# A change to a kernel

A Trainium2 kernel in raw Bass. Each change is traced through the code before it is run; then its result is given, and at the end why.

## The inputs

The reference program's inputs, by name, type and shape:

~~~text
x: float32 [8, 256, 512]
ctx_2048: float32 [8, 256, 512]
L0_xattn_ssm_kernel: float32 [32, 512]
L0_xattn_D: float32 [32]
L0_ffn_gate_w: float32 [16, 512]
L0_ffn_w_gate: float32 [16, 512, 352]
L0_ffn_w_up: float32 [16, 512, 352]
L0_ffn_w_down: float32 [16, 352, 512]
L0_ffn_sw_gate: float32 [512, 704]
L0_ffn_sw_up: float32 [512, 704]
L0_ffn_sw_down: float32 [704, 512]
~~~

## The kernel

This version passes the check below. Parts that the changes do not touch are left out, as marked.

~~~python
import concourse.bass as bass
from concourse import mybir
from contextlib import ExitStack
fp32 = mybir.dt.float32
fp32r = mybir.dt.float32r
bf16 = mybir.dt.bfloat16
int32 = mybir.dt.int32
ALU = mybir.AluOpType
ACT = mybir.ActivationFunctionType
AX = mybir.AxisListType
P = 128
PASSES = ((0, 0), (0, 1), (1, 0))
def wait(eng, sem, value):
    if not (isinstance(value, int) and value <= 0):
        eng.wait_ge(sem, value)
def xattn_moe_kernel(nc, x, ctx, taps, skip, gate_w, w_gate, w_up, w_down, sw_gate, sw_up, sw_down, out):
    B, ROWS, L = x.shape
    H = taps.shape[0]
    HD = ROWS // H
    E, _, I = w_gate.shape
# ... lines 21 to 23 left out
    LB = L // P
    GH = 4
# ... lines 26 to 28 left out
    TT = GR // TR
    GT = TT * P
    PAIRS = HD * (HD + 1) // 2
    PW = PAIRS * B
    POFF = [B * sum(HD - d for d in range(s)) for s in range(HD + 1)]
# ... lines 34 to 39 stand in the diff
    REST = SK[-1]
    UP = IS + E
    EJ = -(-I // P)
    EK = [min(P, I - j * P) for j in range(EJ)]
    HALVES = CAP // P
    NT = NG * TT
    TE = NT * E
# ... lines 47 to 53 stand in the diff
    xn_g = xn_dram.rearrange("(b g t r) l -> g t r b l", b=B, t=TT, r=TR)
    out_g = out.rearrange("b (g t r) l -> g t r b l", t=TT, r=TR)
    out_rows = out.rearrange("b r l -> (b r) l")
# ... lines 57 to 59 left out
    with es:
        def sem(name):
            return es.enter_context(nc.semaphore(name))
# ... lines 63 to 86 left out
        carrier_d = place("carrier_d", [P, 2], fp32)
# ... lines 88 to 92 left out
        xstat = place("xstat", [P, TT, 6], fp32)
        xmv = place("xmv", [P, TT, 2], fp32)
        xve = place("xve", [P, TT], fp32)
        xrs = place("xrs", [P, TT], fp32)
        xnm = place("xnm", [P, TT], fp32)
# ... lines 98 to 130 left out
        kv = place("kv", [P, 2, KB, PW], fp32)
        kv_more = []
        kvh_at = cursor[0]
        kvh = place("kvh", [P, 2, KB, PW], fp32r)
        kvl = place("kvl", [P, 2, KB, PW], fp32r)
        kvl_end = cursor[0]
        for n in range(2):
            cursor[0] = kvh_at + (2 * n + 1) * KB * PW * 4
            kv_more.append(place(f"kv_more{n}", [P, LB, PW], fp32))
        assert cursor[0] <= kvl_end
        cursor[0] = kvl_end
        toep, tlast, tstep = [], [], []
        for n in range(2):
            toep_at = cursor[0]
            toep.append(place(f"toep{n}", [P, 2, L], fp32r))
# ... lines 146 to 148 left out
        zs = place("zs", [P, PW], fp32)
# ... lines 150 to 155 left out
        pad = place("pad", [H, TW], fp32)
        skip_t = place("skip_t", [H, 1], fp32)
        steps_of = place("steps_of", [H, 2, 2 * P], fp32)
        assert cursor[0] <= prod_end
        cursor[0] = xT_at
        padhl = place("padhl", [H, 2, TW], fp32r)
# ... lines 162 to 165 left out
        stephl = place("stephl", [H, 2, 2, 2 * P], fp32r)
# ... lines 167 to 215 left out
        mb = es.enter_context(nc.psum_tensor("mb", [P, 2, 512], fp32))
        weighed = [yo, xn]
# ... lines 218 to 226 stand in the diff
        ctx_in, x_in = sem("ctx_in"), sem("x_in")
        toep_in = [sem("toep_in0"), sem("toep_in1")]
# ... lines 229 to 235 left out
        steps_hl, steps_out = sem("steps_hl"), sem("steps_out")
# ... lines 237 to 241 left out
        x_stat, x_rs, x_nrm = sem("x_stat"), sem("x_rs"), sem("x_nrm")
# ... lines 243 to 245 left out
        kv_m, kv_l = sem("kv_m"), sem("kv_l")
        kv_h = sem("kv_h")
        conv = sem("conv")
# ... lines 249 to 282 left out
        def raw_shared(piece):
            if piece == 2:
# ... lines 285 to 294 stand in the diff
        BY_HALVES = (0, 1, 2, GH, GH + 1)
        FIRST_POOL = 3
        def gu_bank(g, i):
            if isinstance(g, int) and g == NG - 1 and i in (2, 3):
                return yb[:, 2 * i - 3, :]
            return gu[:, i % 2, :]
        def by_halves(n):
            return isinstance(n, int) and n in BY_HALVES
        FIRST_HOMES = {1: ((gu, 0), (yb, 0)), 2: ((yb, 2), (gu, 0)), GH: ((gu, 0), (yb, 0)),
                       GH + 1: ((yb, 2), (yb, 0))}
        def home(n, half):
            return FIRST_HOMES.get(n, ((yb, 0), (yb, 2)))[half] if isinstance(n, int) else ((yb, 0), (yb, 2))[half]
# ... lines 307 to 313 left out
        def _(sp):
            def load_group(g, parts="cx"):
                for t in range(TT):
                    if "c" in parts:
                        sp.dma_start(c_t[:, t, :], c_g[g, t]).then_inc(ctx_in, 16)
                for t in range(TT):
                    if "x" in parts:
                        landed = x_more if isinstance(g, int) and g == 1 else x_in
                        sp.dma_start(x_t[:, bass.ds(g % 3, 1), t, :].rearrange("p s l -> p (s l)"),
                                     x_g[g, t]).then_inc(landed, 16)
            def load_toep(n, k):
                h = toep_dram[n]
                if plain(n):
                    src = bass.AP(h.tensor, h.offset, [[1, P], [TW, 2], [1, L]])
                    sp.dma_start(toep[k][:].bitcast(fp32), src).then_inc(toep_in[k], 16)
                else:
                    src = bass.AP(h.tensor, h.offset + P, [[1, P], [TW, 2], [1, L - P]])
                    sp.dma_start(tlast[k][:].bitcast(fp32), src).then_inc(toep_in[k], 16)
                    h = step_dram[n]
                    src = bass.AP(h.tensor, h.offset, [[1, P], [2 * P, 4], [1, P]])
                    sp.dma_start(tstep[k][:].rearrange("p h d c -> p (h d) c").bitcast(fp32), src)\
                        .then_inc(toep_in[k], 16)
# ... lines 336 to 342 stand in the diff
                    sp.dma_start(raw_shared(piece)[:, 0:IS], sw_gate[rows, :]).then_inc(swraw_in[piece], 16)
                    sp.dma_start(raw_shared(piece)[:, IS:2 * IS], sw_up[rows, :]).then_inc(swraw_in[piece], 16)
# ... lines 345 to 352 left out
            def store(dst_g, src, g, done, signal, count):
                for t in range(TT):
                    wait(sp, done, count + t + 1)
                    sp.dma_start(dst_g[g, t], src[:, t, :]).then_inc(signal, 16)
            def steps(g, heads, post, chunk, ahead):
                for hl in range(GH):
                    if heads:
                        n = GH * g + hl
                        if not (isinstance(n, int) and n + 2 >= H):
                            sp.wait_ge(conv, n + 1)
                            load_toep(n + 2, hl % 2)
                    if hl == 0 and post:
                        store(xn_g, xn, g - 1, t_nrm, xn_out, TT * (g - 1))
                    if hl == 0 and chunk:
                        store(out_g, yo, g - 2, dn_ok, out_out, TT * (g - 2))
                    if hl == 1 and ahead:
                        wait(sp, x1_ok, TT * g)
                        wait(sp, c_tr, TT * (g + 2))
# ... lines 371 to 380 stand in the diff
            sp.wait_ge(c_tr, TT)
            load_group(1, parts="c")
            load_shared(0)
            load_first(2)
            load_first(3)
            load_shared(1)
# ... lines 387 to 401 stand in the diff
            low_done(sp, 2)
            load_shared(LB + 1)
            sp.wait_ge(conv, 5)
            load_toep(6, 0)
            store(xn_g, xn, 0, t_nrm, xn_out, 0)
            sp.wait_ge(conv, 6)
            load_toep(7, 1)
            sp.wait_ge(x1_ok, TT)
            sp.wait_ge(c_tr, TT * 3)
            load_group(3)
            sp.wait_ge(conv, 7)
            load_toep(8, 0)
            low_done(sp, LB)
            load_shared(LB + 2)
            sp.wait_ge(conv, 8)
            load_toep(9, 1)
# ... lines 418 to 431 left out
            sp.wait_ge(conv, H)
# ... lines 433 to 457 left out
        def _(pe):
            def transposes(dst, src):
                for c in range(LB):
                    last = pe.transpose(dst[:, c * P:(c + 1) * P], src(c), ident[:])
                return last
            def free(n, half):
                if isinstance(n, int) and n < GH + 2:
# ... lines 465 to 474 left out
                elif half == 0:
                    wait(pe, d_mul, n)
            def joined(n, s):
# ... lines 478 to 481 left out
                def terms(lb, parts):
                    for i, (m, taps_of) in enumerate(parts):
                        for a, b in PASSES:
                            last = pe.matmul(yb[:, lb, 0:PW], taps_of(a), (kvh, kvl)[b][:, s, m, :],
                                             start=(i == 0 and (a, b) == PASSES[0]),
                                             stop=(i == len(parts) - 1 and (a, b) == PASSES[-1]))
                    return last
                terms(3, ((LB, block(2)),)).then_inc(z_mm, 1)
                terms(0, ((0, block(0)),))
                terms(1, ((0, block(1)), (1, block(0))))
# ... lines 492 to 498 stand in the diff
                        pe.wait_ge(kv0_m, 2)
                    else:
# ... lines 501 to 513 stand in the diff
                for lb in range(LB):
# ... lines 515 to 531 stand in the diff
                    for i, (m, a, b) in enumerate(steps):
                        d = (LB - 1 - lb + m) * P
                        rhs = (kvh, kvl)[b]
                        last = pe.matmul(bank[:, at, 0:PW], toep[s][:, a, d:d + P], rhs[:, s, m, :],
                                         start=(i == 0), stop=(i == len(steps) - 1))
                last.then_inc(conv, 1)
# ... lines 538 to 543 left out
            def prep_q(g):
                wait(pe, lg_ok, g - 1)
                for t in range(TT):
                    pe.wait_ge(x_nrm, TT * g + t + 1)
                    pe.wait_ge(k_ev, TT * g + t + 1)
                    transposes(mb[:, t, :], lambda c: xq[:, t, (LB - 1 - c) * P:(LB - c) * P]).then_inc(q_tr, 1)
            def mixed_out(g, nq, tiles=range(TT)):
                for t in tiles:
                    wait(pe, q_ev, TT * nq + t + 1)
                    pe.wait_ge(d_sum, GH * g + (t + 1) * GH // TT)
                    last = transposes(mb[:, t, :], lambda c: oT[:, LB - 1 - c, t * P:(t + 1) * P])
                    last.then_inc(o_tr, 1)
# ... lines 556 to 560 left out
            def router_waits(g):
                pe.wait_ge(lgT_ok, g + 1)
                pe.wait_ge(n_l, TT * g + TT)
                if not isinstance(g, int) or g < NG - 1:
                    pe.wait_ge(k_ev, TT * g + TT * 2)
            def router(g):
                at = SK[-1]
                for t in range(TT):
                    last = pe.transpose(mb[:, 1, t * E:(t + 1) * E], lgT[at:at + E, t * P:(t + 1) * P],
                                        ident[at:at + E, at:at + E])
                last.then_inc(lg_tr, 1)
            def gate_up(g, i, parts=range(2)):
                j = ORDER[i]
                bank = gu_bank(g, i)
                if isinstance(g, int) and g == 0 and i == 0:
# ... lines 576 to 582 left out
                elif isinstance(g, int) and g == NG - 1:
# ... lines 584 to 592 left out
                for u in parts:
                    m = SK[j] + (E if j == SJ - 1 and u == 0 else 0)
                    for c in range(LB):
                        for a, b in PASSES:
                            col = u * UP + j * P
                            last = pe.matmul(bank[0:m, u * GT:(u + 1) * GT], sw[:, c, a, col:col + m],
                                             xT[:, c, b, :], start=(c == 0 and (a, b) == PASSES[0]),
                                             stop=(c == LB - 1 and (a, b) == PASSES[-1]))
                if 1 in parts:
                    last.then_inc(gu_mm, 1)
            def down(g, tiles=range(TT), chunks=range(-1, SJ - 1)):
                last_chunk = isinstance(g, int) and g == NG - 1
                sums = mb if last_chunk else gu
                later_chunk = isinstance(g, int) and g == NG - 2
                if isinstance(g, int) and g == 0:
# ... lines 608 to 637 left out
            def steps(g, prep, post, chunk):
                if chunk:
                    convolve(GH * g, 0)
                    mixed_out(g - 1, g)
                    down(g - 2)
# ... lines 643 to 650 stand in the diff
                if post:
                    gate_up(g - 1, 0)
                    gate_up(g - 1, 1)
                convolve(GH * g + 2, 2)
# ... lines 655 to 659 left out
                if prep and chunk:
                    prep_q(g + 1)
                if not prep:
                    mixed_out(g, g, [0])
                convolve(GH * g + 3, 3)
                if post:
                    gate_up(g - 1, 4)
                if prep and not chunk:
                    prep_q(g + 1)
                if post:
                    gate_up(g - 1, 5)
            def idle_products(count):
                for _ in range(count):
                    pe.matmul(gu[:, 1, 0:P], ident[:], ident[:], start=True, stop=True)
# ... lines 674 to 681 stand in the diff
            pe.wait_ge(k_ev, 2 * TT)
            for c in range(LB):
                last = pe.transpose(mb[:, 0, c * E:(c + 1) * E], gate_rows[:, c * P:(c + 1) * P], ident[0:E, 0:E])
            last.then_inc(gate_t, 1)
            convolve(2, 2)
            convolve(3, 3)
            pe.wait_ge(gate_h, 1)
            pe.wait_ge(gate_l, 1)
            prep_q(1)
# ... lines 691 to 696 left out
            mixed_out(NG - 1, NG - 1, [1])
# ... lines 698 to 724 left out
            def rows_t(e, k):
                pe.wait_ge(rows_in[k], 16 * HALVES * ((e - k) // 2) + 16 * HALVES if isinstance(e, int)
                           else e * (8 * HALVES) + (16 - 8 * k) * HALVES)
                if isinstance(e, int) and e == 0:
# ... lines 729 to 733 left out
            def expert_gu(e, k, j):
# ... lines 735 to 740 left out
                if isinstance(e, int) and e == 0 and j == TT:
# ... lines 742 to 817 left out
        def _(act):
            def split_shared(piece):
                if piece < LB:
                    act.wait_ge(swraw_in[piece], 32)
                    raw = raw_shared(piece)
                    act.activation(sw[:, piece, 0, 0:IS], raw[:, 0:IS], ACT.Copy)
                    act.activation(sw[:, piece, 0, UP:UP + IS], raw[:, IS:2 * IS], ACT.Copy).then_inc(sw_h, 1)
                else:
                    act.wait_ge(sd_in[(piece - LB) % 2], 32 * ((piece - LB) // 2 + 1)
                                + (16 if piece == SW_PIECES - 1 else 0))
                    for h in range(2):
                        j = 2 * (piece - LB) + h
                        m = SK[j] if j < SJ - 1 else 2 * REST
                        last = act.activation(sd[0:m, j, 0, :], raw_down(piece)[0:m, h, :], ACT.Copy)
                    last.then_inc(sw_h, 1)
            def norm(dst, src, t, rs, nb, signal):
                act.activation(dst, src, ACT.Identity, bias=nb[:, t:t + 1], scale=rs[:, t:t + 1]).then_inc(signal, 1)
# ... lines 835 to 847 left out
            def evacuate(dst, g, arrived, signal, free, free_at):
                for t in range(TT):
# ... lines 850 to 852 left out
                    act.activation(tile, mb[:, t, :].rearrange("p (c w) -> p c w", c=LB), ACT.Copy).then_inc(signal, 1)
            def round_kv(n, s):
                act.wait_ge(kv_m, n)
                if isinstance(n, int) and n == GH + 1:
                    act.wait_ge(conv, n - 2)
                elif not whole(n - 2):
                    act.wait_ge(conv, n - 1)
                nb = LB if plain(n) else KB
                act.activation(kvh[:, s, 0:nb, :], kv[:, s, 0:nb, :], ACT.Copy).then_inc(kv_h, 1)
            def copy_z(n):
                if not plain(n):
                    act.wait_ge(z_mm, n - (PLAIN - 1))
                    act.activation(zs[:], yb[:, 3, 0:PW], ACT.Copy).then_inc(z_cp, 1)
            def keep_logits(g):
# ... lines 867 to 869 left out
                act.activation(lgT[m:m + E, :], gu[m:m + E, 0, 0:GT], ACT.Copy).then_inc(lgT_ok, 1)
            def silu(g, i):
# ... lines 872 to 875 left out
                if i == 0 and not (isinstance(g, int) and g == NG - 1):
                    keep_logits(g)
            def round_mid(g, i):
# ... lines 879 to 882 left out
                act.activation(midh[0:m, j, :], mid[0:m, i % 2, :], ACT.Copy).then_inc(mid_h, 1)
            def round_tokens(g):
                for t in range(TT):
                    act.wait_ge(n_tr, TT * g + t + 1)
                    wait(act, gu_mm, SJ * g)
                    act.activation(xT[:, :, 0, t * P:(t + 1) * P], mb[:, t, :].rearrange("p (c k) -> p c k", c=LB),
                                   ACT.Copy).then_inc(n_h, 1)
            def keep_scores(g):
                act.wait_ge(lg_tr, g + 1)
                act.activation(logits[:, bass.ds(g, 1), :].rearrange("p a e -> p (a e)"), mb[:, 1, 0:TT * E],
                               ACT.Copy).then_inc(lg_ok, 1)
# ... lines 894 to 900 left out
            def first_steps():
                split_shared(LB)
                norm_tokens(0)
                act.wait_ge(taps_out, 16)
                act.wait_ge(steps_out, 16)
                round_tokens(0)
                round_kv(GH + 2, 0)
# ... lines 908 to 911 left out
                round_kv(GH + 3, 1)
# ... lines 913 to 917 left out
                round_kv(GH + 4, 0)
# ... lines 919 to 922 left out
                round_kv(GH + 5, 1)
            def steps(g, prep):
                round_kv(GH * g + 2, 0)
# ... lines 926 to 930 left out
                round_kv(GH * g + 3, 1)
# ... lines 932 to 937 left out
                if prep:
                    round_kv(GH * g + 4, 0)
# ... lines 940 to 947 left out
                if prep:
                    round_kv(GH * g + 5, 1)
# ... lines 950 to 954 left out
            act.dma_start(tap_rows[:], taps).then_inc(taps_in, 16)
            act.dma_start(skip_t[:], skip.rearrange("(h a) -> h a", a=1)).then_inc(skip_in, 16)
# ... lines 957 to 965 stand in the diff
            evacuate(kT, 1, c_tr, k_ev, kv_m, 0)
            split_shared(0)
            act.wait_ge(gate_t, 1)
            act.activation(sw[:, :, 0, IS:UP], mb[:, 0, 0:LB * E].rearrange("p (c e) -> p c e", c=LB),
                           ACT.Copy).then_inc(gate_h, 1)
# ... lines 971 to 977 stand in the diff
            first_steps()
            steps(2, True)
# ... lines 980 to 992 left out
            act.activation(tot_b[:].rearrange("p (e n) -> p e n", n=NT),
                           run_b[:].rearrange("p (e n) -> p e n", n=NT)[:, :, NT - 1:NT].broadcast_to([P, E, NT]),
                           ACT.Copy).then_inc(rt_tot, 1)
            def split_w(e, k, c):
                act.wait_ge(raw_in[k], 32 * ((e - k) // 2) + 32 if isinstance(e, int) else e * 16 + (32 - 16 * k))
                wait(act, e_mm, EJ * e - EJ)
                act.activation(ew[k][:, c, 0, :], raw_w[k][:, c, :], ACT.Copy).then_inc(ew_h, 1)
            def split_d(e, k):
                act.wait_ge(rawd_in[k], 32 * ((e - k) // 2) + 32 if isinstance(e, int) else e * 16 + (32 - 16 * k))
                wait(act, e_dn, HALVES * e - HALVES)
                act.activation(ed[k][:, 0:2, 0, :], raw_d[k][:, 0:2, :], ACT.Copy)
                act.activation(ed[k][0:EK[2], 2, 0, :], raw_d[k][0:EK[2], 2, :], ACT.Copy).then_inc(ed_h, 1)
            def weigh(e, k):
                if isinstance(e, int) and e == 0:
# ... lines 1007 to 1009 left out
                for h in range(HALVES):
                    act.wait_ge(e_dn, HALVES * e + h + 1)
                    wait(act, added, 16 * HALVES * (e - 1))
                    act.activation(weighed[k][:, h, :], mb[:, h, :], ACT.Copy, scale=slot_wts[:, e, h:h + 1]).then_inc(e_ok, 1)
            def round_rows(e, k):
                for h in range(HALVES):
                    act.wait_ge(g_tr, HALVES * e + h + 1)
                    wait(act, e_mm, EJ * e - EJ)
                    act.activation(xgT[k][:, :, 0, h * P:(h + 1) * P],
                                   yb[:, h, :].rearrange("p (c n) -> p c n", c=LB), ACT.Copy).then_inc(g_h, 1)
# ... lines 1020 to 1024 left out
            def e_round(e, k, j):
# ... lines 1026 to 1028 left out
                act.activation(midh[0:m, EJ * k + j, :], mid[0:m, s, :], ACT.Copy).then_inc(e_midh, 1)
# ... lines 1030 to 1070 left out
        def _(pool):
# ... lines 1072 to 1080 left out
            pool.memset(pad[:], 0.0).then_inc(pad_ok, 1)
# ... lines 1082 to 1096 left out
            def inverse_x(g):
                inverse(xrs, xnb, xve, xnm, x_pow, x_stat, g + 1, x_nrm, x_rs)
            def inverse_t(g):
                inverse(trs, tnb, tve, tnm, t_pow, t_stat, g + 1, t_nrm, t_rs)
            def pairs(n, g, hl):
                s = hl % 2
# ... lines 1103 to 1111 stand in the diff
                    w = (HD - d) * B
                    last = pool.tensor_tensor(to[:, :, POFF[d]:POFF[d] + w], src[:, :, 0:w],
                                              src[:, :, d * B:HD * B], ALU.mult)
                if plain(n):
                    last.then_inc(kv_m, 1)
                else:
                    last.then_inc(kv_p, 1)
# ... lines 1119 to 1125 stand in the diff
                    pool.wait_ge(conv, n - 1)
                pool.wait_ge(kv_m, n)
                nb = LB if plain(n) else KB
                pool.tensor_tensor(kvl[:, s, 0:nb, :], kv[:, s, 0:nb, :], kvh[:, s, 0:nb, :].bitcast(fp32), ALU.subtract)\
                    .then_inc(kv_l, 1)
            def low_mid(g, i):
# ... lines 1132 to 1135 left out
                pool.tensor_tensor(midl[0:m, j, :], mid[0:m, i % 2, :], midh[0:m, j, :].bitcast(fp32), ALU.subtract)\
                    .then_inc(mid_l, 1)
            def low_rest(g):
                pool.wait_ge(mid_h, SJ * g + 1)
                pool.tensor_tensor(midh[REST:2 * REST, SJ - 1, :], mid[0:REST, 0, :],
                                   midh[0:REST, SJ - 1, :].bitcast(fp32), ALU.subtract).then_inc(rest_l, 1)
            def split_shared(piece):
                pool.wait_ge(sw_h, piece + 1)
                if piece == LB:
                    pool.tensor_tensor(sd[:, 0:2, 1, :], raw_down(piece), sd[:, 0:2, 0, :].bitcast(fp32),
                                       ALU.subtract).then_inc(sw_lp, 1)
                    return
                for to, at in ((0, 0), (UP, IS)):
                    last = pool.tensor_tensor(sw[:, piece, 1, to:to + IS], raw_shared(piece)[:, at:at + IS],
                                              sw[:, piece, 0, to:to + IS].bitcast(fp32), ALU.subtract)
                last.then_inc(sw_lp, 1)
            def first_steps():
                inverse_t(0)
                split_shared(3)
                pairs(GH + 2, 1, 2)
                low_kv(GH + 2, 0)
# ... lines 1157 to 1163 stand in the diff
                pairs(GH + 4, 2, 0)
                low_mid(0, 2)
                inverse_x(2)
                low_mid(0, 3)
                low_kv(GH + 4, 0)
# ... lines 1169 to 1171 left out
                low_kv(GH + 5, 1)
            def steps(g, prep, rest=True):
# ... lines 1174 to 1178 left out
                low_kv(GH * g + 2, 0)
                pairs(GH * g + 3, g, 3)
                low_kv(GH * g + 3, 1)
# ... lines 1182 to 1184 left out
                if prep:
                    inverse_x(g + 1)
                    low_kv(GH * g + 4, 0)
                    pairs(GH * g + 5, g + 1, 1)
                low_mid(g - 1, 2)
# ... lines 1190 to 1203 stand in the diff
                    inverse_x(0)
                w = (HD - d) * B
                last = pool.tensor_tensor(kv[:, 0, 0:LB, POFF[d]:POFF[d] + w], kT[:, 0, :, 0:w],
# ... lines 1207 to 1210 left out
            pairs(3, 0, 3)
            pairs(GH, 1, 0)
# ... lines 1213 to 1219 stand in the diff
            first_steps()
            steps(2, True, False)
# ... lines 1222 to 1227 left out
            parts = [0]
            def weights(i):
# ... lines 1230 to 1232 left out
                def step(ins):
                    parts[0] += 1
                    ins.then_inc(rt_step, 1)
                    pool.wait_ge(rt_step, parts[0])
# ... lines 1237 to 1240 left out
                step(pool.tensor_tensor(left, w, part(3), ALU.subtract))
                step(pool.tensor_copy(part(4), left))
                step(pool.tensor_tensor(w, left, part(4), ALU.subtract))
# ... lines 1244 to 1254 left out
            def scatter(e, k):
                wait(pool, added, 16 * HALVES * e)
                if isinstance(e, int) and e == 0:
# ... lines 1258 to 1272 left out
            pool.wait_ge(conv, H)
# ... lines 1274 to 1290 left out
        def _(dve):
            links = [0]
            def link(ins):
                links[0] += 1
                ins.then_inc(chain, 1)
                dve.wait_ge(chain, links[0])
            def split_shared(piece):
                dve.wait_ge(sw_h, piece + 1)
                if piece < LB:
                    for to, at in ((0, 0), (UP, IS)):
                        last = dve.tensor_tensor(sw[:, piece, 1, to:to + IS], raw_shared(piece)[:, at:at + IS],
                                                 sw[:, piece, 0, to:to + IS].bitcast(fp32), ALU.subtract)
                    last.then_inc(sw_l, 1)
                else:
                    for h in range(2):
                        j = 2 * (piece - LB) + h
                        m = SK[j] if j < SJ - 1 else 2 * REST
                        last = dve.tensor_tensor(sd[0:m, j, 1, :], raw_down(piece)[0:m, h, :],
                                                 sd[0:m, j, 0, :].bitcast(fp32), ALU.subtract)
                    last.then_inc(sw_l, 1)
            def stats(tile, st, mv, ve, nm, signal, tiles=range(TT)):
                for t in tiles:
                    dve.bn_stats(st[:, t, :], tile(t))
                if TT - 1 not in tiles:
                    return
                dve.drain()
                for t in range(TT):
                    dve.bn_aggr(mv[:, t, :], st[:, t, :])
                dve.drain()
                dve.tensor_scalar(nm[:], mv[:, :, 0:1].rearrange("p t a -> p (t a)"), -1.0, None, ALU.mult)
                dve.tensor_scalar(ve[:], mv[:, :, 1:2].rearrange("p t a -> p (t a)"), EPS, None, ALU.add)\
                    .then_inc(signal, 1)
            def x_tile(g, t):
# ... lines 1324 to 1344 stand in the diff
                else:
                    dve.wait_ge(conv, n + 1)
                dve.wait_ge(q_ev, TT * g + TT)
                wait(dve, d_sum, n)
                if not plain(n):
                    dve.wait_ge(z_ok, n - (PLAIN - 1))
                q = qT[:, bass.ds(g % 2, 1), :, hl * HD * B:(hl + 1) * HD * B].rearrange("p s c w -> p (s c) w")
                def blocks(lo, hi, bank=yb, at=0):
                    for d in range(HD):
                        w = (HD - d) * B
                        pair = bank[:, at:at + hi - lo, POFF[d]:POFF[d] + w].rearrange("p c (a u) -> p c a u", u=2)
                        first = q[:, lo:hi, 0:w].rearrange("p c (a u) -> p c a u", u=2)
                        second = q[:, lo:hi, d * B:HD * B].rearrange("p c (a u) -> p c a u", u=2)
                        last = dve.tensor_tensor(prod[:, lo:hi, d * B // 2:HD * B // 2, d, :], pair, first, ALU.mult)
                        if d:
                            last = dve.tensor_tensor(prod[:, lo:hi, 0:w // 2, HD - d, :], pair, second, ALU.mult)
                    return last
                if by_halves(n) and n == GH:
                    blocks(LB // 2, LB, *home(n, 1)).then_inc(d_half, 1)
# ... lines 1364 to 1369 stand in the diff
                    blocks(0, LB).then_inc(d_mul, 1)
            def add_up(n, g, hl):
                dve.wait_ge(d_mul, n + 1)
                wait(dve, o_tr, TT * g)
                dve.tensor_reduce(oT[:, :, hl * HD * B:(hl + 1) * HD * B].rearrange("p c (a u) -> p c a u", u=2),
                                  prod[:].rearrange("p c a i u -> p c a u i"), AX.X, ALU.add)\
                    .then_inc(d_sum, 1)
            def add_x(g, tiles=range(TT)):
                if isinstance(g, int) and g == 0:
                    low_done(dve, 2)
                if isinstance(g, int) and g == 1:
                    low_done(dve, LB + 1)
                for t in tiles:
                    dve.wait_ge(o_tr, TT * g + t + 1)
                    wait(dve, dn_ok, TT * (g - 1))
                    dve.tensor_tensor(x1_tile(g, t), mb[:, t, ::-1], x_tile(g, t), ALU.add).then_inc(x1_ok, 1)
                dve.wait_ge(x1_ok, TT * g + tiles[-1] + 1)
                wait(dve, t_rs, g)
                dve.tensor_copy(carrier_d[:, 0:1], carrier_d[:, 1:2])
                stats(lambda t: x1_tile(g, t), tstat, tmv, tve, tnm, t_stat, tiles)
            def low_tokens(g):
                for t in range(TT):
# ... lines 1392 to 1394 left out
                    dve.tensor_tensor(xT[:, :, 1, cols], mb[:, t, :].rearrange("p (c n) -> p c n", c=LB),
                                      xT[:, :, 0, cols].bitcast(fp32), ALU.subtract).then_inc(n_l, 1)
            def middle(g, i):
# ... lines 1398 to 1400 left out
                last_group = isinstance(g, int) and g == NG - 1
# ... lines 1402 to 1408 left out
            def low_rest(g):
                dve.wait_ge(mid_h, SJ * g + 1)
                wait(dve, dn_mm, TT * g)
                dve.tensor_tensor(midh[REST:2 * REST, SJ - 1, :], mid[0:REST, 0, :],
                                  midh[0:REST, SJ - 1, :].bitcast(fp32), ALU.subtract).then_inc(rest_l, 1)
            def low_mid(g, i):
# ... lines 1415 to 1417 left out
                dve.tensor_tensor(midl[:, j, :], mid[:, i % 2, :], midh[:, j, :].bitcast(fp32), ALU.subtract)\
                    .then_inc(last_l, 1)
            def chunk_sum(g, tiles=range(TT)):
                for t in tiles:
                    dve.wait_ge(dn_mm, TT * g + t + 1)
                    wait(dve, out_out, 16 * TT * g)
                    sums = mb if isinstance(g, int) and g == NG - 1 else gu
                    dve.tensor_tensor(yo[:, t, :], sums[:, t, :], x1_tile(g, t), ALU.add).then_inc(dn_ok, 1)
            def scores(i):
                tiles = ROUND[i]
                dve.wait_ge(lg_ok, tiles.stop // TT)
                src = logits[:].rearrange("p g (t e) -> p (g t) e", e=E)[:, tiles, :]
                link(dve.tensor_reduce(r_max[:, tiles], src, AX.X, ALU.max))
                dve.tensor_tensor(rep[:, tiles, 0:E], src,
                                  r_max[:, tiles].unsqueeze(2).broadcast_to([P, width(tiles), E]),
                                  ALU.subtract).then_inc(rt, 1)
# ... lines 1434 to 1440 left out
            def slot_columns():
# ... lines 1442 to 1444 left out
                link(dve.memset(col(2), 1.0))
                link(dve.memset(reset[:].rearrange("p (e n) -> p e n", n=NT)[:, :, 0:1], 0.0))
            def find(i):
# ... lines 1448 to 1451 left out
                link(last)
            def choose(i):
                tiles = ROUND[i]
                dve.tensor_reduce(r_sum[:, tiles], top8[:, tiles, 0:TOPK], AX.X, ALU.add)
                link(dve.memset(top8[:, tiles, TOPK:8], -1.0))
                for t in range(tiles.start, tiles.stop):
                    last = dve.match_replace(rep[:, t, :], top8[:, t, :], scp[:, t, :], -2.0)
                link(last)
                link(dve.tensor_tensor(by_tile(chosen_b, tiles), rep[:, tiles, 0:E], scp[:, tiles, 0:E],
                                       ALU.not_equal))
            def rates(i):
                tiles = ROUND[i]
                link(dve.tensor_reduce(r_all[:, tiles], scp[:, tiles, 0:E], AX.X, ALU.add))
                link(dve.scalar_tensor_tensor(out=r_sum[:, tiles], in0=r_all[:, tiles], scalar=1e-20,
# ... lines 1466 to 1470 left out
            def rank_of(first, last):
                cols = slice(first * NT, last * NT)
                dve.wait_ge(rt_mm, 1)
                link(dve.scalar_tensor_tensor(out=rank[:, cols], in0=yb[:, 0, cols], scalar=1.0, in1=chosen_b[:, cols],
                                              op0=ALU.add, op1=ALU.mult))
            def places(first, last):
                cols = slice(first * NT, last * NT)
                link(dve.tensor_scalar(upper[:, cols], rank[:, cols], float(P + 1), None, ALU.is_ge))
                dve.scalar_tensor_tensor(out=rank_in[:, cols], in0=upper[:, cols], scalar=-float(P), in1=rank[:, cols],
                                         op0=ALU.mult, op1=ALU.add)
                dve.scalar_tensor_tensor(out=in_half[:, 0, cols], in0=rank[:, cols], scalar=1.0, in1=upper[:, cols],
                                         op0=ALU.is_ge, op1=ALU.subtract)
                link(dve.scalar_tensor_tensor(out=in_half[:, 1, cols], in0=rank[:, cols], scalar=float(CAP),
# ... lines 1484 to 1491 left out
            def head(n, g, hl):
                multiply(n, g, hl)
                add_up(n, g, hl)
            def gate_low():
                dve.wait_ge(gate_h, 1)
                dve.tensor_tensor(sw[:, :, 1, IS:UP], mb[:, 0, 0:LB * E].rearrange("p (c e) -> p c e", c=LB),
                                  sw[:, :, 0, IS:UP].bitcast(fp32), ALU.subtract).then_inc(gate_l, 1)
            def first_steps():
                add_x(0, [0])
                add_x(0, [1])
                multiply(GH, 1, 0)
                low_tokens(0)
                add_up(GH, 1, 0)
                multiply(GH + 1, 1, 1)
                middle(0, 0)
                add_up(GH + 1, 1, 1)
                middle(0, 1)
                multiply(GH + 2, 1, 2)
                middle(0, 2)
                add_up(GH + 2, 1, 2)
                prep_stats(2)
                middle(0, 3)
                multiply(GH + 3, 1, 3)
                middle(0, 4)
                add_up(GH + 3, 1, 3)
# ... lines 1517 to 1519 left out
            def steps(g, prep):
# ... lines 1521 to 1523 left out
                multiply(GH * g, g, 0)
                chunk_sum(g - 2, [0])
                add_up(GH * g, g, 0)
                chunk_sum(g - 2, [1])
                low_tokens(g - 1)
                for hl in range(1, GH):
                    multiply(GH * g + hl, g, hl)
                    middle(g - 1, 2 * hl - 2)
                    add_up(GH * g + hl, g, hl)
                    if hl == 1:
                        low_rest(g - 1)
                    middle(g - 1, 2 * hl - 1)
                    if hl == 1:
                        if prep:
                            prep_stats(g + 1)
# ... lines 1539 to 1541 left out
                    if hl == 2 and not prep:
                        add_x(g, [0])
            dve.memset(carrier_d[:], 0.0)
            dve.wait_ge(consts, N_INDEX)
            dve.tensor_scalar(row_i[:, 1:2], row_i[:, 0:1], B - 1, None, ALU.bitwise_and)
            link(dve.tensor_scalar(row_i[:, 2:3], row_i[:, 0:1], B.bit_length() - 1, None, ALU.logical_shift_right))
            link(dve.tensor_copy(row_f[:], row_i[:]))
            dve.tensor_scalar(later_row[:], col_i[:], row_f[:, 0:1], None, ALU.is_gt)
            dve.tensor_scalar(earlier_b[:], colmod_i[:], row_f[:, 1:2], None, ALU.is_gt)
            link(dve.tensor_scalar(same_b[:], colmod_i[:], row_f[:, 1:2], None, ALU.is_equal))
            dve.tensor_scalar(iota_c[:], col_i[:], 1.0, None, ALU.add)
            link(dve.tensor_tensor(before_in_b[:], same_b[:], later_row[:], ALU.mult))
            link(dve.tensor_tensor(own_b[:], before_in_b[:], same_b[:], ALU.subtract))
            dve.wait_ge(taps_in, 16)
            dve.wait_ge(pad_ok, 1)
            link(dve.tensor_copy(pad[:, 0:L], tap_rows[:, ::-1]))
            dve.wait_ge(skip_in, 16)
            dve.tensor_tensor(pad[:, L - 1:L], pad[:, L - 1:L], skip_t[:], ALU.add).then_inc(pad_whole, 1)
            dve.wait_ge(pad_whole, 1)
            link(dve.tensor_copy(padhl[:, 0, :], pad[:]))
            dve.tensor_tensor(padhl[:, 1, :], pad[:], padhl[:, 0, :].bitcast(fp32), ALU.subtract).then_inc(taps_hl, 1)
            prep_stats(0)
            dve.wait_ge(k_ev, 1)
            for d in range(FIRST_POOL):
                w = (HD - d) * B
# ... lines 1567 to 1576 stand in the diff
            head(3, 0, 3)
            first_steps()
            steps(2, True)
# ... lines 1580 to 1609 left out
            def low_w(e, k, c):
                dve.wait_ge(ew_h, LB * e + c + 1)
                wait(dve, e_mm, EJ * e - EJ)
                dve.tensor_tensor(ew[k][:, c, 1, :], raw_w[k][:, c, :], ew[k][:, c, 0, :].bitcast(fp32),
                                  ALU.subtract).then_inc(ew_l, 1)
            def low_rows(e, k):
                for h in range(HALVES):
# ... lines 1617 to 1619 left out
                    dve.tensor_tensor(xgT[k][:, :, 1, cols], yb[:, h, :].rearrange("p (c n) -> p c n", c=LB),
                                      xgT[k][:, :, 0, cols].bitcast(fp32), ALU.subtract).then_inc(g_l, 1)
# ... lines 1622 to 1628 left out
            def e_low(e, k, j):
# ... lines 1630 to 1632 left out
                dve.tensor_tensor(midl[0:m, EJ * k + j, :], mid[0:m, s, :],
                                   midh[0:m, EJ * k + j, :].bitcast(fp32), ALU.subtract).then_inc(e_midl, 1)
            def low_d(e, k):
                dve.wait_ge(ed_h, e + 1)
                wait(dve, e_dn, HALVES * e - HALVES)
                dve.tensor_tensor(ed[k][:, 0:2, 1, :], raw_d[k][:, 0:2, :], ed[k][:, 0:2, 0, :].bitcast(fp32),
                                   ALU.subtract)
                dve.tensor_tensor(ed[k][0:EK[2], 2, 1, :], raw_d[k][0:EK[2], 2, :],
                                   ed[k][0:EK[2], 2, 0, :].bitcast(fp32), ALU.subtract).then_inc(ed_l, 1)
# ... lines 1642 to 1715 left out
def kernel(**inputs):
# ... lines 1717 to 1722 left out
    for name in _INS:
        a = _np.ascontiguousarray(inputs[name])
        arrays[f"in_{name}_dram"] = a
        args.append(nc.dram_tensor(f"in_{name}_dram", a.shape, _mybir.dt.from_np(a.dtype), kind="ExternalInput").ap())
    for i, (shape, dtype) in enumerate(_OUTS):
        dt = _mybir.dt.from_np(_np.dtype(dtype))
        args.append(nc.dram_tensor(f"out_{i}_dram", shape, dt, kind="ExternalOutput").ap())
# ... lines 1730 to 1733 left out
~~~

## The check

Each version is built for the chip and then run in the instruction-level simulator with its race detector on. The run must end, and the outputs must be finite and agree with the reference within bounds. A version can fail by a data race, a semaphore race, a deadlock, NaN or inf, wrong values, a read of memory that it has not written, or a refusal by the build. The simulator fills memory that was never written with NaN and refuses most reads of bytes that still belong to an earlier tile.

## Change 1, to the kernel above

~~~diff
--- before.py
+++ after.py
@@ -34,6 +34,7 @@
     TW = P + L
     KB = LB + 1
     PLAIN = 3 * GH
+    WHOLE = GH + 1
     SJ = -(-IS // P)
     SK = [min(P, IS - j * P) for j in range(SJ)]
     ORDER = [SJ - 1] + list(range(SJ - 1))
@@ -47,7 +48,7 @@
     FAR = float(1 << 20)
     toep_dram = nc.dram_tensor("toeplitz_taps", [H, 2, TW], fp32).ap()
     step_dram = nc.dram_tensor("tap_steps", [H, 4, 2 * P], fp32).ap()
-    first_dram = nc.dram_tensor("first_taps", [GH, TW], fp32).ap()
+    first_dram = nc.dram_tensor("first_taps", [WHOLE, TW], fp32).ap()
     xn_dram = nc.dram_tensor("normalised_tokens", [T, L], fp32).ap()
     x_g = x.rearrange("b (g t r) l -> g t r b l", t=TT, r=TR)
     c_g = ctx.rearrange("b (g t r) l -> g t r b l", t=TT, r=TR)
@@ -218,9 +219,8 @@
         egu = [gu[:, 0, :], gu[:, 1, :], yb[:, 3, :]]
         taps_in, taps_out = sem("taps_in"), sem("taps_out")
         skip_in, x_more = sem("skip_in"), sem("x_more")
-        steps_d, steps_h = sem("steps_d"), sem("steps_h")
         pad_whole, first_out = sem("pad_whole"), sem("first_out")
-        first_in = [sem(f"first_in{n}") for n in range(GH)]
+        first_in = [sem(f"first_in{n}") for n in range(WHOLE)]
         gate_in = sem("gate_in")
         swraw_in = [sem(f"swraw_in{piece}") for piece in range(LB)]
         sd_in = [sem("sd_in0"), sem("sd_in1")]
@@ -285,10 +285,10 @@
                 return x1[:].rearrange("p a t l -> p (a t l)")[:, 0:2 * IS]
             return sw_raw[:, piece % 2 if piece < 2 else 0, :]
         def whole(n):
-            return isinstance(n, int) and n < GH
+            return isinstance(n, int) and n < WHOLE
         def whole_kv(n):
-            if n < 2:
-                return kv[:, n, 0:LB, :]
+            if n < 2 or n == GH:
+                return kv[:, n % 2, 0:LB, :]
             return kv_more[n - 2][:]
         def plain(n):
             return isinstance(n, int) and n < PLAIN
@@ -336,7 +336,7 @@
             def load_first(n):
                 h = first_dram[n]
                 src = bass.AP(h.tensor, h.offset, [[1, P], [1, L]])
-                sp.dma_start(toep[n % 2][:, n // 2, :].bitcast(fp32), src).then_inc(first_in[n], 16)
+                sp.dma_start(toep[n % 2][:, n // 2 % 2, :].bitcast(fp32), src).then_inc(first_in[n], 16)
             def load_shared(piece):
                 if piece < LB:
                     rows = slice(piece * P, (piece + 1) * P)
@@ -371,10 +371,10 @@
                         load_group(g + 2)
             load_group(0, parts="c")
             load_group(0, parts="x")
-            load_group(1, parts="x")
             sp.dma_start(gate_rows[:], gate_w).then_inc(gate_in, 16)
             sp.wait_ge(first_out, 16)
             load_first(0)
+            load_group(1, parts="x")
             load_first(1)
             sp.wait_ge(taps_hl, 1)
             sp.dma_start(toep_dram, padhl[:].bitcast(fp32)).then_inc(taps_out, 16)
@@ -387,15 +387,15 @@
             load_shared(2)
             sp.wait_ge(steps_hl, 1)
             sp.dma_start(step_dram, stephl[:].rearrange("n h d c -> n (h d) c").bitcast(fp32)).then_inc(steps_out, 16)
-            sp.wait_ge(conv, 3)
-            sp.wait_ge(taps_out, 16)
-            load_toep(4, 0)
+            sp.wait_ge(conv, 1)
+            load_first(GH)
             sp.wait_ge(sw_h, 1)
             low_done(sp, 0)
             load_shared(3)
             sp.wait_ge(c_tr, TT * 2)
             load_group(2)
             sp.wait_ge(conv, 4)
+            sp.wait_ge(taps_out, 16)
             load_toep(5, 1)
             load_shared(LB)
             sp.wait_ge(sw_h, 3)
@@ -492,7 +492,7 @@
                 terms(2, ((1, step(1)), (2, block(0))))
                 pe.wait_ge(z_cp, n - (PLAIN - 1))
                 terms(3, ((0, step(0)), (2, block(1)), (3, block(0)))).then_inc(conv, 1)
-            def convolve(n, hl, between=None, at_block=LB // 2):
+            def convolve(n, hl, between=None):
                 s = hl % 2
                 if whole(n):
                     if n == 0:
@@ -501,13 +501,14 @@
                         pe.wait_ge(kv_m, n)
                     pe.wait_ge(first_in[n], 16)
                 else:
-                    pe.wait_ge(kv_h, n + 1 - GH)
-                    pe.wait_ge(kv_l, n + 1 - GH)
+                    pe.wait_ge(kv_h, n + 1 - WHOLE)
+                    pe.wait_ge(kv_l, n + 1 - WHOLE)
                     if plain(n):
-                        pe.wait_ge(toep_in[s], 16 * ((n - GH - s) // 2 + 1))
+                        pe.wait_ge(toep_in[s], 16 * ((n - GH - s) // 2 + s))
                     else:
-                        pe.wait_ge(toep_in[s], 16 * n - (16 * s + 8 * PLAIN + 8 * GH - 32))
+                        pe.wait_ge(toep_in[s], 16 * n - (8 * PLAIN + 8 * GH - 16))
                 free(n, 0)
+                turns = between if isinstance(between, dict) else {LB // 2: between} if between else {}
                 if not plain(n):
                     joined(n, s)
                     return
@@ -515,17 +516,16 @@
                     if lb == LB // 2:
                         if by_halves(n):
                             last.then_inc(conv_half, 1)
-                        if between and at_block == LB // 2:
-                            between()
+                    if lb in turns:
+                        turns[lb]()
+                    if lb == LB // 2:
                         free(n, 1)
-                    elif between and lb == at_block:
-                        between()
                     bank, at = home(n, lb // 2)
                     at += lb % 2
                     if whole(n):
                         for m in range(lb + 1):
                             d = (LB - 1 - lb + m) * P
-                            last = pe.matmul(bank[:, at, 0:PW], toep[s][:, n // 2, d:d + P].bitcast(fp32),
+                            last = pe.matmul(bank[:, at, 0:PW], toep[s][:, n // 2 % 2, d:d + P].bitcast(fp32),
                                              whole_kv(n)[:, m, :], start=(m == 0), stop=(m == lb))
                         continue
                     steps = [(m, a, b) for m in range(lb + 1) for a, b in PASSES]
@@ -643,8 +643,8 @@
                     normalised(g - 1)
                     convolve(GH * g + 1, 1)
                 else:
-                    convolve(GH * g, 0, lambda: mixed_out(g - 1, g, [0]))
-                    mixed_out(g - 1, g, [1])
+                    convolve(GH * g, 0, {LB // 2: lambda: mixed_out(g - 1, g, [0]),
+                                         LB - 1: lambda: mixed_out(g - 1, g, [1])})
                     convolve(GH * g + 1, 1, lambda: normalised(g - 1))
                 if prep:
                     prep_ctx(g + 1)
@@ -674,8 +674,8 @@
             pe.wait_ge(consts, N_IDENT)
             idle_products(5)
             prep_ctx(0)
-            idle_products(16)
-            convolve(0, 0, lambda: prep_q(0), 1)
+            idle_products(17)
+            convolve(0, 0, {1: lambda: prep_q(0)})
             prep_ctx(1)
             convolve(1, 1)
             pe.wait_ge(gate_in, 16)
@@ -957,9 +957,7 @@
             act.wait_ge(consts, N_HALF)
             act.activation(ready[:], half_neg[:, 0:1], ACT.Copy)
             act.wait_ge(pad_whole, 1)
-            act.dma_start(first_dram, pad[0:GH, :]).then_inc(first_out, 16)
-            act.wait_ge(steps_d, 2)
-            act.activation(stephl[:, 0, :, :], steps_of[:], ACT.Copy).then_inc(steps_h, 1)
+            act.dma_start(first_dram, pad[0:WHOLE, :]).then_inc(first_out, 16)
             evacuate(kT, 0, c_tr, k_ev, c_tr, 0)
             norm_q(0)
             evacuate(qT, 0, q_tr, q_ev, q_tr, 0)
@@ -971,7 +969,6 @@
             split_shared(1)
             split_shared(2)
             norm_q(1)
-            round_kv(GH, 0)
             round_kv(GH + 1, 1)
             evacuate(qT, 1, q_tr, q_ev, d_mul, 0)
             split_shared(3)
@@ -1103,9 +1100,11 @@
                 pool.wait_ge(k_ev, TT * g + TT)
                 if isinstance(n, int) and GH <= n < GH + 2:
                     pool.wait_ge(conv, n - GH + 1)
+                elif isinstance(n, int) and n == GH + 2:
+                    pool.wait_ge(conv, n - 1)
                 elif not whole(n):
-                    pool.wait_ge(kv_h, n - 1 - GH)
-                    pool.wait_ge(kv_l, n - 1 - GH)
+                    pool.wait_ge(kv_h, n - 1 - WHOLE)
+                    pool.wait_ge(kv_l, n - 1 - WHOLE)
                 to = whole_kv(n) if whole(n) else kv[:, s, 0:LB, :]
                 src = kT[:, bass.ds(g % 2, 1), :, hl * HD * B:(hl + 1) * HD * B].rearrange("p s c w -> p (s c) w")
                 for d in range(HD):
@@ -1119,7 +1118,7 @@
                     pool.wait_ge(kv_p, n - (PLAIN - 1))
                     pool.tensor_tensor(kv[:, s, LB, :], kv[:, s, 0, :], kv[:, s, 1, :], ALU.add).then_inc(kv_m, 1)
             def low_kv(n, s):
-                pool.wait_ge(kv_h, n + 1 - GH)
+                pool.wait_ge(kv_h, n + 1 - WHOLE)
                 if isinstance(n, int) and n == GH + 1:
                     pool.wait_ge(conv, n - 1)
                 elif not whole(n - 2):
@@ -1157,7 +1156,7 @@
                 pairs(GH + 3, 1, 3)
                 split_shared(LB)
                 low_kv(GH + 3, 1)
-                pool.wait_ge(kv_l, GH)
+                pool.wait_ge(kv_l, 2 * GH - WHOLE)
                 low_rest(0)
                 pool.wait_ge(rest_l, 1)
                 low_mid(0, 1)
@@ -1190,14 +1189,6 @@
                 low_mid(g - 1, 3)
                 if prep:
                     low_kv(GH * g + 5, 1)
-            pool.wait_ge(pad_whole, 1)
-            pool.tensor_tensor(steps_of[:, 0, :], pad[:, 0:2 * P], pad[:, P:3 * P], ALU.subtract).then_inc(steps_d, 1)
-            pool.tensor_tensor(steps_of[:, 1, :], pad[:, 2 * P:4 * P], pad[:, P:3 * P], ALU.subtract)\
-                .then_inc(steps_d, 1)
-            pool.wait_ge(steps_d, 2)
-            pool.wait_ge(steps_h, 1)
-            pool.tensor_tensor(stephl[:, 1, :, :], steps_of[:], stephl[:, 0, :, :].bitcast(fp32), ALU.subtract)\
-                .then_inc(steps_hl, 1)
             pool.wait_ge(k_ev, 1)
             for d in range(FIRST_POOL, HD):
                 if d == HD - 2:
@@ -1213,7 +1204,6 @@
             inverse_x(1)
             pairs(GH + 1, 1, 1)
             split_shared(0)
-            low_kv(GH, 0)
             split_shared(2)
             low_kv(GH + 1, 1)
             split_shared(1)
@@ -1324,21 +1314,22 @@
                 return x_t[:, bass.ds(g % 3, 1), t, :].rearrange("p s l -> p (s l)")
             def x1_tile(g, t):
                 return x1[:, bass.ds(g % 2, 1), t, :].rearrange("p s l -> p (s l)")
-            def prep_stats(g):
+            def prep_stats(g, tiles=range(TT)):
                 if isinstance(g, int) and g == 1:
                     dve.wait_ge(x_more, 32)
                 else:
                     dve.wait_ge(x_in, 32 * g if not isinstance(g, int) or g else 32)
                 wait(dve, x_rs, g)
-                dve.tensor_copy(carrier_d[:, 0:1], carrier_d[:, 1:2])
-                stats(lambda t: x_tile(g, t), xstat, xmv, xve, xnm, x_stat)
+                if 0 in tiles:
+                    dve.tensor_copy(carrier_d[:, 0:1], carrier_d[:, 1:2])
+                stats(lambda t: x_tile(g, t), xstat, xmv, xve, xnm, x_stat, tiles)
             def join(n):
                 if not plain(n):
                     dve.wait_ge(conv, n + 1)
                     dve.wait_ge(z_cp, n - (PLAIN - 1))
                     both = yb[:, 2:LB, 0:PW]
                     dve.tensor_tensor(both, both, zs[:].unsqueeze(1).broadcast_to([P, 2, PW]), ALU.add).then_inc(z_ok, 1)
-            def multiply(n, g, hl):
+            def multiply(n, g, hl, between=None):
                 join(n)
                 if by_halves(n) and n != GH:
                     dve.wait_ge(conv_half, BY_HALVES.index(n) + 1)
@@ -1364,6 +1355,8 @@
                     blocks(0, LB // 2, *home(n, 0)).then_inc(d_mul, 1)
                 elif by_halves(n):
                     blocks(0, LB // 2, *home(n, 0)).then_inc(d_half, 1)
+                    if between:
+                        between()
                     dve.wait_ge(conv, n + 1)
                     blocks(LB // 2, LB, *home(n, 1)).then_inc(d_mul, 1)
                 else:
@@ -1567,10 +1560,16 @@
                 last = dve.tensor_tensor(kv[:, 0, 0:LB, POFF[d]:POFF[d] + w], kT[:, 0, :, 0:w],
                                          kT[:, 0, :, d * B:HD * B], ALU.mult)
             last.then_inc(kv0_m, 1)
-            prep_stats(1)
+            dve.tensor_tensor(steps_of[:, 0, :], pad[:, 0:2 * P], pad[:, P:3 * P], ALU.subtract)
+            link(dve.tensor_tensor(steps_of[:, 1, :], pad[:, 2 * P:4 * P], pad[:, P:3 * P], ALU.subtract))
+            link(dve.tensor_copy(stephl[:, 0, :, :], steps_of[:]))
+            dve.tensor_tensor(stephl[:, 1, :, :], steps_of[:], stephl[:, 0, :, :].bitcast(fp32), ALU.subtract)\
+                .then_inc(steps_hl, 1)
             dve.wait_ge(steps_hl, 1)
             dve.wait_ge(first_out, 16)
-            head(0, 0, 0)
+            prep_stats(1, [0])
+            multiply(0, 0, 0, lambda: prep_stats(1, [1]))
+            add_up(0, 0, 0)
             head(1, 0, 1)
             gate_low()
             head(2, 0, 2)
~~~

### Trace

1. The diff, in order.
 - `WHOLE = 5`; `first_dram` and `first_in` grow to five; `steps_d` and `steps_h` go.
 - `whole` covers n = 4; `whole_kv(4)` is `kv[:, 0]`.
 - `load_first` indexes `n // 2 % 2`; SP moves the group-1 x load and replaces `load_toep(4, 0)` by `load_first(4)`.
 - `convolve`: kv and `toep_in` counts, and a dict of turns; `mixed_out(..., [1])` moves before block 3; 17 idle products.
 - ACT: five rows stored to `first_dram`; `stephl` rounding and `round_kv(4)` removed.
 - Pool: waits in `pairs` and `low_kv`, the `kv_l` constant, the step arithmetic and `low_kv(4)` removed.
 - DVE: takes the step arithmetic; `prep_stats(1)` is split around half of `multiply(0)`.

2. `toep_in` counts. Is a load miscounted now that head 4 posts to `first_in[4]`? `toep_in[0]` receives heads 6, 8, 10, and `toep_in[1]` receives 5, 7, 9, 11, 16 each. The wait `16 * ((n - GH - s) // 2 + s)` gives n=5: 16; n=6: 16; n=7: 32; n=10: 48; n=11: 64. Each equals the loads through its own head. From n = 12 each load posts 32: slot 0 reaches 48 + 32 = 80, slot 1 reaches 64 + 32 = 96. The new form 16n - (96 + 32 - 16) = 16n - 112 gives n=12: 80; n=13: 96; n=14: 112. All match.

3. `kv_h` and `kv_l` counts. The first `round_kv` and `low_kv` are now for head 5, so after head n the count is n - 4. `n + 1 - WHOLE` gives 1 for head 5 and 3 for head 7. `pool.wait_ge(kv_l, 2 * GH - WHOLE)` is 3, which is heads 5, 6, 7. `pairs(7)` waits `kv_h` and `kv_l` at 7 - 1 - 5 = 1, so head 5's split of `kv` slot 1 is complete; for n = 8 it is 2, head 6. `kv_m` still rises once per `pairs`, so `round_kv(5)` at 5 is right.

4. Can `pairs(6)` overwrite `kv[:, 0]` while PE reads it for head 4? Head 4 is read raw by `whole_kv(4)`. The new branch waits `conv` at 5, posted by head 4's last matmul. `pairs(4)` itself waits `conv` 1, so head 0 is finished with that slot. PE waits `kv_m` 4 before head 4. Both directions are ordered.

5. The overlay of `kv_more` on `kvh` and `kvl`. In units of KB*PW*4 bytes, `kv_more0` starts at 1 (`kvh` slot 1) and `kv_more1` at 3 (`kvl` slot 1). `round_kv(5)` waits `conv` 3 (head 2 done), `low_kv(5)` waits `conv` 4 (head 3 done). `round_kv(6, 0)` now skips its conv wait because `whole(4)` holds. Does anything read `kvh` slot 0 before? Head 4 no longer does, and heads 0 to 3 use `kv` or slot 1's bytes. `round_kv(7)` sees n - 2 = 5, not whole, and waits `conv` 6. Closed.

6. `toep[0]` for head 4. `load_first(4)` writes half 4 // 2 % 2 = 0 after `conv` 1; head 0 used that half and head 2 uses half 1. PE waits `first_in[4]` at 16. `first_dram` row 4 exists through `pad[0:WHOLE, :]`, and SP waited `first_out` earlier. `load_toep(6, 0)` overwrites both halves only after `conv` 5. `load_toep(5, 1)` keeps `conv` 4 and regains `taps_out`. Later loads follow on SP in program order.

7. The step arithmetic on DVE. The two `tensor_tensor` reads use `pad`, whose last writer is DVE, already awaited at `pad_whole`. L = P*LB covers the column slices up to 4P inside TW. The second write is linked; VectorE is strict FIFO by the Trainium skill's PSUM page, so the linked second completion also covers the first. The copy to `stephl[:, 0]` is linked before the subtraction reads it. The VectorE page warns that its pipeline drain does not make a same-engine read-after-write safe; the links supply the semaphore it asks for. The shapes [H, 2, 256] agree.

8. Who else uses those bytes? `steps_of` and `pad` lie in `prod`; DVE waits `steps_hl` and `first_out` before `multiply(0)` writes `prod`. `stephl` lies over `sil` and `mid`; ACT waits `steps_out` in `first_steps` before it writes `sil`, and SP posts that after `steps_hl`. Lines 162 to 165 are left out, so any other overlay there is not judged.

9. Does the later `steps_hl` stall SP in a cycle? DVE needs `x_in` 32, `k_ev` 1 and the constants, all fed by SP's earlier loads. The x load for group 1 comes after `first_out`, which ACT posts on `pad_whole`, itself independent of that load. No cycle appears.

10. `prep_stats(1, [0])` runs `bn_stats` for tile 0 and returns, since TT - 1 = 1 is not in the list. The second call runs tile 1, drains, then aggregates both tiles, so `xstat` is complete. Its waits `x_more` 32 and `x_rs` 1 were already met by the first call, so the skipped carrier copy loses no ordering. It sits after `d_half` for head 0 and before `conv` 1; PE does not need `x_stat` 2 to reach `conv` 1, as `prep_q(0)` uses group 0.

11. PE turns. `convolve(0, 0, {1: ...})` calls `prep_q(0)` at block 1 as formerly. For `convolve(4)` the turns are at 2 and 3; `conv_half` is posted before the turn and `free(n, 1)` after it, as formerly. `mixed_out(0, 1, [1])` waits `q_ev` 4 and `d_sum` 4. DVE's `head(3)` supplies `d_sum` 4 from `conv` 4. `q_ev` 4 follows `prep_q(1)` and ACT's `round_kv(5)`, which needs `conv` 3 and `kv_m` 5; `pairs(5)` needs `conv` 2. Nothing there needs `conv` 5. The transpose goes to `mb` bank 1 between closed groups in `gu` and `yb`.

12. Pool blocking on `conv` 5 in `pairs(6)`: before it come `inverse_t(0)`, from both `add_x(0)` tiles, whose `o_tr` is 1 and 2, posted inside `convolve(4)`, and `split_shared(3)`. `add_x`'s `low_done(dve, 2)` needs pool's earlier split of piece 2, which sits after `conv` 2. Progress continues.

13. Weighing. No fault was met. The riskiest new access is PE's raw read of `kv[:, 0]` for head 4, closed by `pool.wait_ge(conv, n - 1)` in `pairs(6)`. The residual doubt lies in omitted lines of `free` and the overlays. The forecast is a pass.

Verdict before the run: it passes the check (chance of passing: 86 in 100).

### Result

The version passed the check. It also gave the right result on a Trainium2 chip.

## Why change 1 passed

A near version failed with a data race:

~~~text
RaceCondition: Single-core race (core 0)
WRITE(carrier_d_60) without proper synchronization with prior op WRITE(carrier_d_60) which is DVE instruction #29, but this WRITE is only synchronized with DVE instructions through #28.
Prior Instruction I-7022 : DVE TensorCopy wait:S[x_rs]>=1 out=[dt.float32@carrier_d_60_set:[[2, 128], [1, 1]]] in=[dt.float32@carrier_d_60_set+1:[[2, 128], [1, 1]]] 
Current Instruction I-7043 : DVE TensorCopy wait:S[x_rs]>=1 out=[dt.float32@carrier_d_60_set:[[2, 128], [1, 1]]] in=[dt.float32@carrier_d_60_set+1:[[2, 128], [1, 1]]] 
~~~

From that version to this one:

~~~diff
--- before.py
+++ after.py
@@ -1321,5 +1321,6 @@
                     dve.wait_ge(x_in, 32 * g if not isinstance(g, int) or g else 32)
                 wait(dve, x_rs, g)
-                dve.tensor_copy(carrier_d[:, 0:1], carrier_d[:, 1:2])
+                if 0 in tiles:
+                    dve.tensor_copy(carrier_d[:, 0:1], carrier_d[:, 1:2])
                 stats(lambda t: x_tile(g, t), xstat, xmv, xve, xnm, x_stat, tiles)
             def join(n):
~~~

The change could most easily have broken where `prep_stats(1)` is split in two on the Vector queue. The first call, with tiles `[0]`, copies `carrier_d`, runs one `bn_stats`, and leaves `stats` at `if TT - 1 not in tiles: return`, before either `dve.drain()`. In the near version the second call copied the same column again. Its only waits, `x_more` and `x_rs`, were already met and say nothing about the first copy's completion. The message names that pair: two DVE TensorCopy instructions, I-7022 and I-7043, both with `S[x_rs]>=1`, both writing `carrier_d`, the later one synchronized only through #28 while the earlier is #29.

The line `if 0 in tiles:` leaves one copy per group. The second call then runs `bn_stats` for tile 1 into its own slice and reaches the first `dve.drain()` before `bn_aggr` reads both.

`add_x` also copies the carrier on each partial call. There `dve.wait_ge(x1_ok, TT * g + tiles[-1] + 1)` stands first: it awaits a DVE add issued after the earlier copy. The rule, that queue order on the Vector engine does not order two writes, comes from the message. The VectorE page says its pipeline drain is no data-visibility fence and measures stale read-after-write, not this write-write case.

The trace in hindsight. The forecast was right. Step 10 touched the deciding place: it saw that the first call returns early and that the second skips the carrier copy. It argued only that the skip "loses no ordering", and did not ask what a second copy without a drain between would do, so the guard's purpose went unnamed. Step 13 placed the main risk at `kv[:, 0]`, which steps 3 to 5 close with counts that recount correctly. One clause is false: step 9 has the constants fed by SP's earlier loads, but the printed SP stream up to its `steps_hl` wait loads no constants, and the taps and skip that DVE also needs arrive by ACT's DMAs. Its conclusion that there is no cycle agrees with the pass. The overlay doubt in step 8 and the `free` doubt in step 13 rest on left-out lines, as does the progress argument in step 12 through `inverse_t` and `low_done`. The pass and the right chip result show no failure from them in those runs.

To carry over. When a Vector helper is split into partial calls and an early return skips its drain, check each write that every call repeats to the same bytes, and find the own-completion wait or drain that stands between the two writes.
